# A change to a kernel

A Trainium2 kernel in raw Bass. Each change is traced through the code before it is run; then its result is given, and at the end why.

## The inputs

From the reference program:

~~~python
kernel_name = 'mk_gps_d2_gnn_r32_f79c3d'
~~~

The reference program's inputs, by name, type and shape:

~~~text
x: float32 [625, 256]
src: int32 [20000]
dst: int32 [20000]
L0_gnn_W: float32 [4, 256, 64]
L0_gnn_a_src: float32 [4, 64]
L0_gnn_a_dst: float32 [4, 64]
L0_mix_kln_weight: float32 [8, 1, 32]
L0_mix_kln_bias: float32 [8, 1, 32]
L0_mix_vln_weight: float32 [8, 1, 32]
L0_mix_vln_bias: float32 [8, 1, 32]
L0_ffn_Wr: float32 [256, 8]
L0_ffn_br: float32 [8]
L0_ffn_W1: float32 [8, 256, 256]
L0_ffn_b1: float32 [8, 256]
L0_ffn_g1: float32 [8, 256]
L0_ffn_be1: float32 [8, 256]
L0_ffn_m1: float32 [8, 256]
L0_ffn_v1: float32 [8, 256]
L0_ffn_W2: float32 [8, 256, 256]
L0_ffn_b2: float32 [8, 256]
L0_ffn_g2: float32 [8, 256]
L0_ffn_be2: float32 [8, 256]
L0_ffn_m2: float32 [8, 256]
L0_ffn_v2: float32 [8, 256]
L0_ffn_Wo: float32 [8, 256, 256]
L0_ffn_bo: float32 [8, 256]
L1_gnn_W1: float32 [256, 512]
L1_gnn_b1: float32 [512]
L1_gnn_W2: float32 [512, 512]
L1_gnn_b2: float32 [512]
L1_gnn_W3: float32 [512, 512]
L1_gnn_b3: float32 [512]
L1_gnn_Wfc: float32 [512, 256]
L1_gnn_bfc: float32 [256]
L1_mix_Wq: float32 [256, 8, 256]
L1_mix_bq: float32 [8, 256]
L1_mix_Wk: float32 [256, 8, 256]
L1_mix_bk: float32 [8, 256]
L1_mix_Wv: float32 [256, 8, 256]
L1_mix_bv: float32 [8, 256]
L1_mix_Wo: float32 [8, 256, 256]
L1_mix_bo: float32 [256]
L1_mix_proj: float32 [256, 256]
L1_mix_W1: float32 [256, 256]
L1_mix_bias1: float32 [256]
L1_mix_W2: float32 [256, 256]
L1_mix_bias2: float32 [256]
L1_mix_g1: float32 [256]
L1_mix_beta1: float32 [256]
L1_mix_g2: float32 [256]
L1_mix_beta2: float32 [256]
L1_ffn_router_w1: float32 [256, 128]
L1_ffn_router_b1: float32 [128]
L1_ffn_router_w2: float32 [128, 6]
L1_ffn_router_b2: float32 [6]
L1_ffn_expert_w1: float32 [6, 256, 256]
L1_ffn_expert_b1: float32 [6, 256]
L1_ffn_expert_w2: float32 [6, 256, 256]
L1_ffn_expert_b2: float32 [6, 256]
L1_ffn_expert_w3: float32 [6, 256, 256]
L1_ffn_expert_b3: float32 [6, 256]
~~~

## The kernel

This version passes the check below. Parts that the changes do not touch are left out, as marked.

~~~python
from contextlib import ExitStack
import numpy as np
import concourse.bass as bass
from concourse import mybir
F32 = mybir.dt.float32
F16 = mybir.dt.float16
F32R = mybir.dt.float32r
BF16 = mybir.dt.bfloat16
I32 = mybir.dt.int32
ALU = mybir.AluOpType
ACT = mybir.ActivationFunctionType
AX = mybir.AxisListType
N = 625
R = 125
T = N // R
D = 256
P = 128
KB = D // P
NF = 628
CH = NF // 2
NE = 20000
EP = 125
CHUNKS = NE // EP
BANK = 512
LO = 313
HI = N - LO
FIELD = 12
GROUP = 32
GROUPS = CHUNKS // GROUP
# ... lines 30 to 40 stand in the diff
WQ, WK, WV, WO = range(4)
MH, MO = 8, 32
class Own:
    def __init__(self, eng, sem):
        self.eng, self.sem, self.count = eng, sem, 0
    def add(self, instruction):
        self.count += 1
        instruction.then_inc(self.sem, 1)
    def settle(self):
        self.eng.wait_ge(self.sem, self.count)
class Scope:
    def __init__(self, nc, ctx, part):
        self.nc, self.ctx, self.part = nc, ctx, part
    def sb(self, name, shape, dt=F32):
        return self.ctx.enter_context(self.nc.sbuf_tensor(f"{self.part}_{name}", shape, dt))
    def parts(self, name, shape):
        return self.sb(name + "_hi", shape, F32R), self.sb(name + "_lo", shape, F32R)
    def ps(self, name, shape):
        return self.ctx.enter_context(self.nc.psum_tensor(f"{self.part}_{name}", shape, F32))
    def sem(self, name):
        return self.nc.alloc_semaphore(f"{self.part}_{name}")
def rows(ap):
    return ap.rearrange("(t p) d -> p t d", p=R)
def spread(ap, n):
    return ap.rearrange("(a d) -> a d", a=1).to_broadcast([n, ap.shape[0]])
def halves(ap):
    return ap.rearrange("p (c n) -> p c n", c=2)
def rest(engine, parts, whole, at=()):
    hi, lo = parts
    at = at or slice(None)
# ... lines 71 to 84 left out
def tile_moments(nc, own, w, src, t):
    own.add(nc.vector.bn_stats(w.stats[:, t, :], src[:, t, :]))
def all_moments(nc, own, w):
    own.settle()
    for t in range(T):
        ins = nc.vector.bn_aggr(w.mv[:, t, :], w.stats[:, t, :])
    ins.then_inc(w.var_ready, 1)
def moments(nc, own, w, src):
    for t in range(T):
        tile_moments(nc, own, w, src, t)
    all_moments(nc, own, w)
def standardize(nc, own, w, nth, src, dst, done):
    own.eng.wait_ge(w.rstd_ready, nth + 1)
    for t in range(T):
        nc.vector.tensor_scalar(dst[:, t, :], src[:, t, :], w.mv[:, t, 0:1], w.rstd[:, t:t + 1],
                                ALU.subtract, ALU.mult).then_inc(done, 1)
def normalize(nc, own, w, nth, src, dst, done):
    moments(nc, own, w, src)
    standardize(nc, own, w, nth, src, dst, done)
def deviation(nc, own, w, nth, eps):
    own.eng.wait_ge(w.var_ready, nth + 1)
# ... lines 106 to 112 stand in the diff
        dst_f, src_f = a.sb("dst_f", [EP, CHUNKS]), a.sb("src_f", [EP, CHUNKS])
        in_high, field, column = (a.sb(n, [EP, CHUNKS]) for n in ("in_high", "field", "column"))
# ... lines 115 to 122 stand in the diff
        low, high = a.sb("low", [R, T, LO], I32), a.sb("high", [R, T, LO], I32)
# ... lines 124 to 135 stand in the diff
        consts, zeros = a.sem("consts"), a.sem("zeros")
        earlier_counts = a.sem("earlier_counts")
        hot, src_hot, away_ready, split_edges, hot_used, counted, unloaded, decoded, summed = (
            a.sem(n) for n in ("hot", "src_hot", "away_ready", "split_edges", "hot_used", "counted", "unloaded", "decoded", "summed"))
        vec = a.sem("vec")
# ... lines 141 to 147 stand in the diff
            sp.dma_start(dst_i[:], inp["dst"].rearrange("(p c) -> p c", p=EP)).then_inc(edges_in, 16)
            sp.dma_start(src_i[:], inp["src"].rearrange("(p c) -> p c", p=EP)).then_inc(edges_in, 16)
            sp.dma_start(g.x[:], rows(inp["x"])).then_inc(x_in, 16)
            for k in range(KB):
                sp.dma_start(w_gat[:, k], inp["L0_gnn_W"][:, k * P:(k + 1) * P, :].rearrange("h p o -> p h o")).then_inc(gat_in, 16)
            sp.dma_start(av_src[:].rearrange("p h o -> p (h o)"), spread(inp["L0_gnn_a_src"].rearrange("h o -> (h o)"), R)).then_inc(gat_in, 16)
# ... lines 154 to 159 stand in the diff
            nc.gpsimd.iota(node_no[:], [[1, N + 1]], base=0, channel_multiplier=0,
                           allow_small_or_imprecise_dtypes=True).then_inc(consts, 1)
            nc.gpsimd.memset(g.ones[:], 1.0).then_inc(consts, 1)
            pool_eng.wait_ge(consts, 2)
            nc.gpsimd.affine_select(out=g.ident[:], in_=g.ones[:], compare_op=ALU.is_equal, fill=0.0, base=0,
                                    pattern=[[-1, P]], channel_multiplier=1).then_inc(consts, 1)
# ... lines 166 to 172 stand in the diff
                if n >= 2:
                    pool_eng.wait_ge(summed, n - 1)
                nc.gpsimd.tensor_tensor(total_lo, total_lo, low[:], ALU.add)
# ... lines 176 to 181 stand in the diff
            pool_eng.wait_ge(sq_ready, 1)
            own.add(nc.gpsimd.tensor_single_scalar(var[:], var[:], 1.0 / (MO - 1), ALU.mult))
            own.settle()
# ... lines 185 to 200 stand in the diff
            dve.wait_ge(edges_in, 32)
            own.add(nc.vector.tensor_copy(dst_f[:], dst_i[:]))
# ... lines 203 to 207 left out
            nc.vector.scalar_tensor_tensor(column[:], in_high[:], -float(LO), src_f[:], ALU.mult, ALU.add).then_inc(split_edges, 1)
# ... lines 209 to 223 left out
            def one_hot_group(group):
                one_hots(group, 0)
                with dve.Fori(0, (GROUP - 2) // UNROLL) as i:
                    for j in range(UNROLL):
                        one_hots(group, i * UNROLL + (j + 1), src=j not in SCALAR_HOT)
                one_hots(group, GROUP - 1, last=True)
            def decode(group):
                dve.wait_ge(unloaded, T * (group + 1))
                if group >= 2:
                    dve.wait_ge(summed, group - 1)
                to_low, to_high = (low[:], high[:, :, 0:HI]) if group else (total_lo, total_hi)
                nc.vector.tensor_single_scalar(to_low, packed[:, group % 2], 2 ** FIELD - 1, ALU.bitwise_and)
                nc.vector.tensor_single_scalar(to_high, packed[:, group % 2, :, 0:HI], FIELD, ALU.logical_shift_right).then_inc(decoded, 1)
# ... lines 237 to 242 left out
            heads = g.xn[:].rearrange("p t (h o) -> p t h o", o=MO)
            own.add(nc.vector.tensor_reduce(mean[:], heads, AX.X, ALU.add))
# ... lines 245 to 268 stand in the diff
            decode(3)
            dve.wait_ge(base, 1)
# ... lines 271 to 281 stand in the diff
                with act.Fori(0, BODIES) as body:
                    before = body * PER_BODY + group * BODIES * PER_BODY
                    act.wait_ge(src_hot, before + 1)
                    for n, j in enumerate(SCALAR_HOT):
                        c = body * UNROLL + (j + 1 + GROUP * group)
                        nc.scalar.activation(away[:, n], node_no[:, 0:LO + 1], ACT.Abs, bias=neg_column[:, bass.ds(c, 1)]).then_inc(away_ready, 1)
                    for n, j in enumerate(SCALAR_HOT):
                        i = body * UNROLL + (j + 1)
                        c = i + GROUP * group
                        if group:
                            act.wait_ge(hot_used, i + ((GROUP - 1) * (group - 1) + 1))
                        act.wait_ge(away_ready, before + (n + 1))
                        nc.scalar.activation(hot_src[:, bass.ds(i, 1), :].rearrange("p a n -> p (a n)"), away[:, n], ACT.Relu,
                                             bias=field[:, bass.ds(c, 1)], scale=neg_field[:, bass.ds(c, 1)]).then_inc(src_hot, 1)
            def unload(group):
                for t in range(T):
                    act.wait_ge(counted, T * group + t + 1)
                    if group >= 2:
                        act.wait_ge(decoded, group - 1)
                    nc.scalar.copy(packed[:, group % 2, t], cnt[t][0:R, 0:LO]).then_inc(unloaded, 1)
# ... lines 302 to 304 left out
            nc.scalar.mul(neg_field[:], field[:], -1.0).then_inc(src_hot, 1)
# ... lines 306 to 308 left out
            source_hots(2)
            unload(1)
# ... lines 311 to 318 stand in the diff
                nc.scalar.copy(g.h[:, 2 * i:2 * i + n, :, 0:GO],
                               aux[i][0:R, 0:n * D].rearrange("p (t h o) -> p t h o", t=n, h=GH)).then_inc(h_ready, 1)
            source_hots(3)
# ... lines 322 to 327 stand in the diff
                for b in range(P // MO):
# ... lines 329 to 337 stand in the diff
                for t in range(T):
                    if first and group:
                        pe.wait_ge(unloaded, T * (group - 1) + t + 1)
# ... lines 341 to 346 left out
            def count_group(group):
# ... lines 348 to 362 left out
                pe.wait_ge(hot, GROUP * (group + 1))
# ... lines 364 to 368 left out
            for t in range(T):
                for k in range(KB):
# ... lines 371 to 376 stand in the diff
                for k in range(KB):
                    mm = nc.tensor.matmul(aux[t // 2][0:R, (t % 2) * D:(t % 2 + 1) * D], g.xT[:, k, t * R:(t + 1) * R],
                                          w_gat[:, k].rearrange("p h o -> p (h o)"), start=k == 0, stop=k == KB - 1)
# ... lines 380 to 385 stand in the diff
                for t in range(T):
                    mm = nc.tensor.matmul(aux[k][:, 0:P], key[:, t, k * P:(k + 1) * P], val[:, t, k * P:(k + 1) * P],
# ... lines 388 to 390 left out
            for t in range(T):
                for k in range(KB):
                    at = (t % 2) * D + k * P
# ... lines 394 to 622 stand in the diff
        self.xn, self.x1 = a.sb("xn", [R, T, D]), a.sb("x1", [R, T, D])
        self.xT = a.sb("xT", [P, KB, NF])
        self.edges = a.sb("edges", [R, T, NF])
        self.deg = a.sb("deg", [R, T])
        self.affine = a.sb("affine", [P, 2, len(BATCH_NORM), KB * E0])
        self.stats, self.mv = a.sb("stats", [R, T, 6]), a.sb("mv", [R, T, 2])
        self.rstd, self.minus_half = a.sb("rstd", [R, T]), a.sb("minus_half", [R, T])
# ... lines 630 to 636 stand in the diff
    g.first_w = [a.sb(f"w{m}", [P, KB, D]) for m in range(3)]
    g.first_w_in = a.sem("w_in")
def load_first_weights(sp, inp, g, layer):
    for m, name in enumerate(EXPERT_WEIGHTS[layer]):
        sp.dma_start(g.first_w[m][:], inp[f"L{layer}_ffn_{name}"][0].rearrange("(k p) h -> p k h", p=P)).then_inc(g.first_w_in, 16)
# ... lines 642 to 671 left out
def run_experts(nc, inp, g, layer, nth):
# ... lines 673 to 675 left out
    E = W[0].shape[0]
# ... lines 677 to 679 left out
    with ExitStack() as ctx:
# ... lines 681 to 693 left out
        big, sums, best, second = (a.sb(n, [R, T]) for n in ("big", "sums", "best", "second"))
        gateT = a.sb("gateT", [E, N])
        b3 = a.sb("b3", [E, D])
        par = a.sb("par", [E, 2, D])
# ... lines 698 to 701 left out
        aux = a.ps("aux", [P, BANK])
        par_in, gate_in, w_in = a.sem("par_in"), a.sem("gate_in"), [g.first_w_in, a.sem("w_in1")]
        xn_ready, xt_mm, xt_ready, xt_hi = (a.sem(n) for n in ("xn_ready", "xt_mm", "xt_ready", "xt_hi"))
        order_ready, par_mm, par_ready, rh_mm, rh_ready = (
# ... lines 706 to 710 left out
        vec, pool = a.sem("vec"), a.sem("pool")
        block = ctx.enter_context(nc.Block())
        @block.sync
        def _(sp):
# ... lines 715 to 737 left out
        def _(pool_eng):
# ... lines 739 to 762 left out
        def _(dve):
# ... lines 764 to 798 left out
            def make_gates(source):
                for b in range(BANKS):
                    at = slice(2 * b, min(2 * b + 2, T))
# ... lines 802 to 1008 left out
def run_heads(nc, inp, g, nth):
    H, KD = inp["L1_mix_bq"].shape
# ... lines 1011 to 1024 left out
        xT = a.parts("xT", [P, KB, NF])
# ... lines 1026 to 1040 left out
        aux = a.ps("aux", [P, BANK])
# ... lines 1042 to 1051 left out
        block = ctx.enter_context(nc.Block())
        @block.sync
        def _(sp):
            with sp.Fori(0, H - 1) as h:
                for m in (WK, WQ, WV, WO):
                    sp.wait_ge(w_lo[m], h + 1)
                    load_head_weights(sp, inp, g, h + 1, m)
# ... lines 1059 to 1376 left out
def convolve(nc, inp, g, nth):
    DH = inp["L1_gnn_W2"].shape[0]
# ... lines 1379 to 1381 left out
    with ExitStack() as ctx:
# ... lines 1383 to 1392 left out
        row = a.sb("row", [R, 2, DH])
# ... lines 1394 to 1399 left out
        aux = a.ps("aux", [P, BANK])
# ... lines 1401 to 1406 left out
        block = ctx.enter_context(nc.Block())
# ... lines 1408 to 1428 left out
        def _(pool_eng):
            own = Own(pool_eng, pool)
            nc.gpsimd.memset(attT[:, :, N:NF], 0.0).then_inc(zeros, 1)
            for i in range(4):
                pool_eng.wait_ge(w_hi, i + 1)
                nc.gpsimd.tensor_tensor(wg[i][1][:], raw[i], wg[i][0][:].bitcast(F32), ALU.subtract).then_inc(w_lo, 1)
                if i == 1:
                    deviation(nc, own, g, nth, 1e-6)
            deviation(nc, own, g, nth + 1, 1e-6)
            deviation(nc, own, g, nth + 2, 1e-5)
        @block.vector
        def _(dve):
# ... lines 1441 to 1446 left out
            def hidden_rows(layer):
                def low(t):
# ... lines 1449 to 1463 left out
            def affine(n, scale, shift, out, done):
# ... lines 1465 to 1487 left out
            for b in range(3):
                n = min(2, T - 2 * b)
                dve.wait_ge(ff_mm, b + 1)
                to = g.att[:, 2 * b:2 * b + n]
# ... lines 1492 to 1515 left out
        def _(act):
# ... lines 1517 to 1560 left out
        def _(pe):
# ... lines 1562 to 1622 left out
def store(nc, g, out):
    with ExitStack() as ctx:
        a = Scope(nc, ctx, "store")
        stored = a.sem("stored")
        block = ctx.enter_context(nc.Block())
        @block.sync
        def _(sp):
            sp.dma_start(rows(out), g.x1[:]).then_inc(stored, 16)
            sp.wait_ge(stored, 16)
def gps_two_layers(nc, inp, out):
    with ExitStack() as ctx:
        g = Shared(Scope(nc, ctx, "g"))
        share_first_weights(g, Scope(nc, ctx, "first"))
# ... lines 1636 to 1643 stand in the diff
                share_heads(g, Scope(nc, heads, "first_head"), *inp["L1_mix_bq"].shape)
                run_experts(nc, inp, g, 0, 1)
# ... lines 1646 to 1653 left out
    arrays, inp = {}, {}
# ... lines 1655 to 1657 left out
        inp[name] = nc.dram_tensor(f"in_{name}", value.shape, mybir.dt.from_np(value.dtype), kind="ExternalInput").ap()
# ... lines 1659 to 1661 left out
~~~

## The check

Each version is built for the chip and then run in the instruction-level simulator with its race detector on. The run must end, and the outputs must be finite and agree with the reference within bounds. A version can fail by a data race, a semaphore race, a deadlock, NaN or inf, wrong values, a read of memory that it has not written, or a refusal by the build. The simulator fills memory that was never written with NaN and refuses most reads of bytes that still belong to an earlier tile.

## Change 1, to the kernel above

~~~diff
--- before.py
+++ after.py
@@ -30,11 +30,11 @@
 UNROLL = 10
 SCALAR_HOT = (1, 3, 6, 8)
 BODIES, PER_BODY = (GROUP - 2) // UNROLL, len(SCALAR_HOT)
-assert GROUP * EP < 2 ** FIELD and (GROUP - 2) % UNROLL == 0 and GROUPS * GROUP == CHUNKS
+assert GROUPS == 5 and GROUP * EP < 2 ** FIELD and (GROUP - 2) % UNROLL == 0 and GROUPS * GROUP == CHUNKS
 PASSES = ((0, 0), (1, 0), (0, 1))
 GH, GO = 4, 64
 LEAK = 0.2
-NONE = -1e30
+FAR = 1e30
 BATCH_NORM = ("b", "g", "be", "m", "v")
 E0 = 8
 EXPERT_WEIGHTS = (("W1", "W2", "Wo"), ("expert_w1", "expert_w2", "expert_w3"))
@@ -106,7 +106,7 @@
     own.add(nc.gpsimd.tensor_single_scalar(w.rstd[:], w.mv[:, :, 1], eps, ALU.add))
     own.settle()
     nc.gpsimd.tensor_tensor(w.rstd[:], w.rstd[:], w.minus_half[:], ALU.pow).then_inc(w.rstd_ready, 1)
-def count_edges_and_mix(nc, inp, g):
+def count_mix_and_attend(nc, inp, g):
     with ExitStack() as ctx:
         a = Scope(nc, ctx, "count")
         dst_i, src_i = a.sb("dst_i", [EP, CHUNKS], I32), a.sb("src_i", [EP, CHUNKS], I32)
@@ -115,8 +115,9 @@
         neg_field, neg_column = a.sb("neg_field", [EP, CHUNKS]), a.sb("neg_column", [EP, CHUNKS])
         node_no = a.sb("node_no", [EP, N + 1], F16)
         away = a.sb("away", [EP, len(SCALAR_HOT), LO + 1], F16)
-        hot_dst = a.sb("hot_dst", [EP, GROUP, N + 1], BF16)
-        hot_src = a.sb("hot_src", [EP, GROUP, LO + 1], BF16)
+        dst_space, src_space = a.sb("dst_space", [EP, GROUP * (N + 1) // 2]), a.sb("src_space", [EP, GROUP * (LO + 1) // 2])
+        hot_dst = dst_space[:].bitcast(BF16).rearrange("p (c n) -> p c n", c=GROUP)
+        hot_src = src_space[:].bitcast(BF16).rearrange("p (c n) -> p c n", c=GROUP)
         packed = a.sb("packed", [R, 2, T, LO], I32)
         total = a.sb("total", [R, T, N], I32)
         total_lo, total_hi = total[:, :, 0:LO], total[:, :, LO:N]
@@ -124,12 +125,29 @@
         w_gat = a.sb("w_gat", [P, KB, GH, GO])
         av_src, av_dst = a.sb("av_src", [R, GH, GO]), a.sb("av_dst", [R, GH, GO])
         ln_w = [a.sb(f"mix_ln{i}", [R, D]) for i in range(4)]
-        prod = a.sb("prod", [R, T, GH, GO])
+        work = a.sb("work", [R, 5, T * D])
+        prod = work[:, 0].rearrange("p (t h o) -> p t h o", t=T, h=GH)
+        dev, sq = (work[:, i].rearrange("p (t h o) -> p t h o", t=T, h=MH) for i in (1, 2))
+        key, val = (work[:, i].rearrange("p (t d) -> p t d", t=T) for i in (3, 4))
         mean = a.sb("mean", [R, T, MH])
-        dev, sq = a.sb("dev", [R, T, MH, MO]), a.sb("sq", [R, T, MH, MO])
         var, half = a.sb("var", [R, T, MH]), a.sb("half", [R, T, MH])
-        key, val = a.sb("key", [R, T, D]), a.sb("val", [R, T, D])
         kv = a.sb("kv", [P, KB, P])
+        par = a.sb("par", [2 * len(BATCH_NORM) * E0, D])
+        src_rows = a.sb("src_rows", [R, GH, N])
+        scoreT = a.sb("scoreT", [T, GH, R])
+        dst_leak, nearest = a.sb("dst_leak", [R, T, GH]), a.sb("nearest", [R, T, GH])
+        far = a.sb("far", [R, 1])
+        den = a.sb("den", [R, 2, GH])
+        exponent = a.sb("exponent", [P, 2, KB * E0])
+        source_scores = nc.dram_tensor("source_scores", (GH, T, R), F32, kind="Internal").ap()
+        work_flat = work[:].rearrange("p a d -> p (a d)")
+        spare = [x[:].rearrange("p t d -> p (t d)") for x in (g.x, g.xn)]
+        level = [[work_flat[:, (b * GH + h) * N:(b * GH + h + 1) * N] for h in range(GH)] for b in range(2)]
+        level.append([spare[h // 2][:, h % 2 * N:(h % 2 + 1) * N] for h in range(GH)])
+        weightT = src_space[:, 0:2 * T * GH * R].rearrange("p (b h s j) -> p b h s j", b=2, h=GH, s=T)
+        mask = dst_space[:, 0:2 * N].rearrange("p (b n) -> p b n", b=2)
+        edgesT = dst_space[:, 2 * N:4 * N].rearrange("p (b s j) -> p b s j", b=2, s=T)
+        agg = dst_space[:, 4 * N:4 * N + 2 * D].rearrange("p (b h o) -> p b h o", b=2, h=GH)
         cnt = [a.ps(f"cnt{t}", [P, BANK]) for t in range(T)]
         aux = [a.ps(f"aux{i}", [P, BANK]) for i in range(3)]
         x_in, edges_in, gat_in, mix_in = (a.sem(n) for n in ("x_in", "edges_in", "gat_in", "mix_in"))
@@ -141,7 +159,16 @@
         xn_ready, xt_mm, xt_ready, h_mm, h_ready = (a.sem(n) for n in ("xn_ready", "xt_mm", "xt_ready", "h_mm", "h_ready"))
         dev_ready, sq_ready, kv_in, kv_ready, kv_mm, kv_block, out_mm, base = (
             a.sem(n) for n in ("dev_ready", "sq_ready", "kv_in", "kv_ready", "kv_mm", "kv_block", "out_mm", "base"))
-        dn_ready, pool = a.sem("dn_ready"), a.sem("pool")
+        pool = a.sem("pool")
+        score_ready, score_mm, score_copied, score_out, rows_in = (
+            a.sem(n) for n in ("score_ready", "score_mm", "score_copied", "score_out", "rows_in"))
+        leaked, scaled, edges_ready, mask_ready, edges_mm, edges_turned, maxed, weighted, turned, tails, used, agg_mm, agg_made = (
+            a.sem(n) for n in ("leaked", "scaled", "edges_ready", "mask_ready", "edges_mm", "edges_turned", "maxed", "weighted",
+                               "turned", "tails", "used", "agg_mm", "agg_made"))
+        par_in, par_mm, deg_mm, degrees = (a.sem(n) for n in ("par_in", "par_mm", "deg_mm", "degrees"))
+        AGG_END = GH * (GO + 1)
+        PARS = 2 * len(BATCH_NORM) * E0
+        PAR = 256
         block = ctx.enter_context(nc.Block())
         @block.sync
         def _(sp):
@@ -154,6 +181,15 @@
             sp.dma_start(av_dst[:].rearrange("p h o -> p (h o)"), spread(inp["L0_gnn_a_dst"].rearrange("h o -> (h o)"), R)).then_inc(gat_in, 16)
             for i, n in enumerate(("kln_weight", "kln_bias", "vln_weight", "vln_bias")):
                 sp.dma_start(ln_w[i][:], spread(inp["L0_mix_" + n].rearrange("h a o -> (h a o)"), R)).then_inc(mix_in, 16)
+            load_first_weights(sp, inp, g, 0)
+            for layer in range(2):
+                for i, name in enumerate(BATCH_NORM):
+                    at = (layer * len(BATCH_NORM) + i) * E0
+                    sp.dma_start(par[at:at + E0], inp[f"L0_ffn_{name}{layer + 1}"]).then_inc(par_in, 16)
+            sp.wait_ge(score_copied, 1)
+            sp.dma_start(source_scores.rearrange("h t r -> t h r"), scoreT[:]).then_inc(score_out, 16)
+            sp.wait_ge(score_out, 16)
+            sp.dma_start(src_rows[:].rearrange("p h n -> p (h n)"), spread(source_scores.rearrange("h t r -> (h t r)"), R)).then_inc(rows_in, 16)
         @block.gpsimd
         def _(pool_eng):
             own = Own(pool_eng, pool)
@@ -166,7 +202,6 @@
             nc.gpsimd.memset(kv[:], 0.0).then_inc(zeros, 1)
             nc.gpsimd.memset(g.xT[:, :, N:NF], 0.0).then_inc(zeros, 1)
             nc.gpsimd.memset(g.edges[:, :, N:NF], 0.0).then_inc(zeros, 1)
-            nc.gpsimd.memset(g.edgesT[:, :, N:NF], 0.0).then_inc(zeros, 1)
             nc.gpsimd.memset(g.h[:, :, :, GO:GO + 1], 1.0).then_inc(zeros, 1)
             def add_counts(n):
                 pool_eng.wait_ge(decoded, n + 1)
@@ -176,6 +211,8 @@
                 nc.gpsimd.tensor_tensor(total_hi, total_hi, high[:, :, 0:HI], ALU.add).then_inc(summed, 1)
             own.add(nc.gpsimd.memset(g.minus_half[:], -0.5))
             own.add(nc.gpsimd.memset(half[:], 0.5))
+            own.add(nc.gpsimd.memset(far[:], FAR))
+            own.add(nc.gpsimd.memset(exponent[:], -0.5))
             deviation(nc, own, g, 0, 1e-5)
             pool_eng.wait_ge(xn_ready, T)
             nc.gpsimd.tensor_tensor(g.x1[:], g.x[:], g.xn[:], ALU.add).then_inc(base, 1)
@@ -185,16 +222,28 @@
             own.add(nc.gpsimd.tensor_tensor(var[:], var[:], half[:], ALU.pow))
             own.settle()
             nc.gpsimd.tensor_single_scalar(var[:], var[:], 1e-5, ALU.add).then_inc(dev_ready, 1)
-            pool_eng.wait_ge(dn_ready, 1)
-            pool_eng.wait_ge(mix_in, 64)
-            flat = dev[:].rearrange("p t h o -> p t (h o)")
-            for wt, bias, to in ((ln_w[0], ln_w[1], key), (ln_w[2], ln_w[3], val)):
-                own.add(nc.gpsimd.tensor_tensor(to[:], flat, wt[:].unsqueeze(1).to_broadcast([R, T, D]), ALU.mult))
-            own.settle()
-            for wt, bias, to in ((ln_w[0], ln_w[1], key), (ln_w[2], ln_w[3], val)):
-                nc.gpsimd.tensor_tensor(to[:], to[:], bias[:].unsqueeze(1).to_broadcast([R, T, D]), ALU.add).then_inc(kv_in, 1)
-            for n in range(1, GROUPS - 1):
-                add_counts(n)
+            add_counts(1)
+            add_counts(2)
+            pool_eng.wait_ge(score_ready, 2)
+            nc.gpsimd.tensor_single_scalar(dst_leak[:], g.score_dst[:], -LEAK, ALU.mult).then_inc(leaked, 1)
+            add_counts(3)
+            pool_eng.wait_ge(xt_ready, 1)
+            bias, scale, shift, mean_, var_ = (g.affine[:, :, i] for i in range(len(BATCH_NORM)))
+            own.add(nc.gpsimd.tensor_single_scalar(var_, var_, 1e-3, ALU.add))
+            own.add(nc.gpsimd.tensor_tensor(bias, bias, mean_, ALU.subtract))
+            own.settle()
+            own.add(nc.gpsimd.tensor_tensor(var_, var_, exponent[:], ALU.pow))
+            own.settle()
+            own.add(nc.gpsimd.tensor_tensor(scale, scale, var_, ALU.mult))
+            own.settle()
+            own.add(nc.gpsimd.tensor_tensor(bias, bias, scale, ALU.mult))
+            own.settle()
+            nc.gpsimd.tensor_tensor(bias, bias, shift, ALU.add)
+            pool_eng.wait_ge(degrees, 1)
+            nc.gpsimd.tensor_single_scalar(g.deg[:], g.deg[:], 1.0, ALU.add).then_inc(degrees, 1)
+            pool_eng.wait_ge(degrees, 2)
+            nc.gpsimd.tensor_tensor(g.deg[:], g.deg[:], g.minus_half[:], ALU.pow)
+            deviation(nc, own, g, 1, 1e-5)
         @block.vector
         def _(dve):
             own = Own(dve, vec)
@@ -245,24 +294,32 @@
             own.settle()
             own.add(nc.vector.tensor_single_scalar(mean[:], mean[:], 1.0 / MO, ALU.mult))
             own.settle()
-            own.add(nc.vector.tensor_tensor(dev[:], heads, mean[:].unsqueeze(3).to_broadcast([R, T, MH, MO]), ALU.subtract))
-            own.settle()
-            own.add(nc.vector.tensor_tensor(sq[:], dev[:], dev[:], ALU.mult))
-            own.settle()
-            nc.vector.tensor_reduce(var[:], sq[:], AX.X, ALU.add).then_inc(sq_ready, 1)
+            own.add(nc.vector.tensor_tensor(dev, heads, mean[:].unsqueeze(3).to_broadcast([R, T, MH, MO]), ALU.subtract))
+            own.settle()
+            own.add(nc.vector.tensor_tensor(sq, dev, dev, ALU.mult))
+            own.settle()
+            nc.vector.tensor_reduce(var[:], sq, AX.X, ALU.add).then_inc(sq_ready, 1)
+            one_hot_group(2)
+            decode(1)
             dve.wait_ge(dev_ready, 1)
             own.add(nc.vector.reciprocal(var[:], var[:]))
             own.settle()
-            nc.vector.tensor_tensor(dev[:], dev[:], var[:].unsqueeze(3).to_broadcast([R, T, MH, MO]), ALU.mult).then_inc(dn_ready, 1)
-            one_hot_group(2)
-            decode(1)
+            own.add(nc.vector.tensor_tensor(dev, dev, var[:].unsqueeze(3).to_broadcast([R, T, MH, MO]), ALU.mult))
+            own.settle()
+            dve.wait_ge(mix_in, 64)
+            flat = dev.rearrange("p t h o -> p t (h o)")
+            for wt, bias, to in ((ln_w[0], ln_w[1], key), (ln_w[2], ln_w[3], val)):
+                own.add(nc.vector.tensor_tensor(to, flat, wt[:].unsqueeze(1).to_broadcast([R, T, D]), ALU.mult))
+            own.settle()
+            for wt, bias, to in ((ln_w[0], ln_w[1], key), (ln_w[2], ln_w[3], val)):
+                nc.vector.tensor_tensor(to, to, bias[:].unsqueeze(1).to_broadcast([R, T, D]), ALU.add).then_inc(kv_in, 1)
             dve.wait_ge(h_ready, 3)
             dve.wait_ge(gat_in, 64)
-            for av, to in ((av_src, g.score_src), (av_dst, g.score_dst)):
-                own.add(nc.vector.tensor_tensor(prod[:], g.h[:, :, :, 0:GO], av[:].unsqueeze(1).to_broadcast([R, T, GH, GO]), ALU.mult))
+            for n, (av, to) in enumerate(((av_src, g.score_src), (av_dst, g.score_dst))):
+                own.add(nc.vector.tensor_tensor(prod, g.h[:, :, :, 0:GO], av[:].unsqueeze(1).to_broadcast([R, T, GH, GO]), ALU.mult))
                 own.settle()
-                own.add(nc.vector.tensor_reduce(to[:], prod[:], AX.X, ALU.add))
-                own.settle()
+                nc.vector.tensor_reduce(to[:], prod, AX.X, ALU.add).then_inc(score_ready, 1)
+                dve.wait_ge(score_ready, n + 1)
             one_hot_group(3)
             decode(2)
             one_hot_group(4)
@@ -271,11 +328,68 @@
             for t in range(T):
                 dve.wait_ge(out_mm, min(t // 2 * 2 + 2, T))
                 nc.vector.tensor_tensor(g.x1[:, t], g.x1[:, t], aux[t // 2][0:R, (t % 2) * D:(t % 2 + 1) * D], ALU.add)
-            decode(4)
-            dve.wait_ge(decoded, GROUPS)
-            dve.wait_ge(earlier_counts, 1)
-            nc.vector.tensor_tensor(g.edges[:, :, 0:LO], g.edges[:, :, 0:LO], low[:], ALU.add)
-            nc.vector.tensor_tensor(g.edges[:, :, LO:N], g.edges[:, :, LO:N], high[:, :, 0:HI], ALU.add)
+            last = packed[:, (GROUPS - 1) % 2]
+            def last_counts(t):
+                dve.wait_ge(unloaded, T * (GROUPS - 1) + t + 1)
+                own.add(nc.vector.tensor_single_scalar(low[:, t], last[:, t], 2 ** FIELD - 1, ALU.bitwise_and))
+                own.add(nc.vector.tensor_single_scalar(high[:, t, 0:HI], last[:, t, 0:HI], FIELD, ALU.logical_shift_right))
+                if t == 0:
+                    dve.wait_ge(earlier_counts, 1)
+                own.settle()
+                own.add(nc.vector.tensor_tensor(g.edges[:, t, 0:LO], g.edges[:, t, 0:LO], low[:, t], ALU.add))
+                nc.vector.tensor_tensor(g.edges[:, t, LO:N], g.edges[:, t, LO:N], high[:, t, 0:HI], ALU.add).then_inc(edges_ready, 1)
+            def negated_scores(t):
+                for h in range(GH):
+                    dve.wait_ge(scaled, GH * t + h + 1)
+                    to = level[t % 3][h]
+                    own.add(nc.vector.scalar_tensor_tensor(to, src_rows[:, h], g.score_dst[:, t, h:h + 1], to, ALU.subtract, ALU.min))
+            def maxima(t):
+                dve.wait_ge(mask_ready, t + 1)
+                own.settle()
+                for h in range(GH):
+                    to = level[t % 3][h]
+                    nc.vector.tensor_tensor_reduce(to, to, mask[:, t % 2], 1.0, FAR, ALU.add, ALU.min, nearest[:, t, h:h + 1]).then_inc(maxed, 1)
+            def weigh(t):
+                dve.wait_ge(edges_turned, t + 1)
+                for h in range(GH):
+                    dve.wait_ge(turned, GH * t + h + 1)
+                    nc.vector.tensor_tensor(weightT[:, t % 2, h, 0:4], cnt[h][0:R, 0:4 * R].rearrange("p (s j) -> p s j", s=4),
+                                            edgesT[:, t % 2, 0:4], ALU.mult).then_inc(used, 1)
+                nc.vector.tensor_tensor(weightT[:, t % 2, :, 4], cnt[4][0:R, 0:GH * R].rearrange("p (h j) -> p h j", h=GH),
+                                        edgesT[:, t % 2, 4:5].to_broadcast([R, GH, R]), ALU.mult).then_inc(tails, 1)
+            def finish(t):
+                dve.wait_ge(agg_mm, t + 1)
+                b = t % 2
+                sums = aux[0][0:R, 0:AGG_END].rearrange("p (h o) -> p h o", h=GH)
+                own.add(nc.vector.tensor_single_scalar(den[:, b], sums[:, :, GO], 1e-9, ALU.max))
+                own.settle()
+                own.add(nc.vector.reciprocal(den[:, b], den[:, b]))
+                own.settle()
+                nc.vector.tensor_tensor(agg[:, b], sums[:, :, 0:GO], den[:, b].unsqueeze(2).to_broadcast([R, GH, GO]), ALU.mult).then_inc(agg_made, 1)
+                dve.wait_ge(agg_made, t + 1)
+                to = g.x1[:, t]
+                own.add(nc.vector.scalar_tensor_tensor(to, agg[:, b].rearrange("p h o -> p (h o)"), 0.0, to, ALU.max, ALU.add))
+                own.settle()
+                tile_moments(nc, own, g, g.x1, t)
+            dve.wait_ge(rows_in, 16)
+            for t in range(3):
+                negated_scores(t)
+            last_counts(0)
+            last_counts(1)
+            for t in range(T):
+                maxima(t)
+                if t + 2 < T:
+                    last_counts(t + 2)
+                if t >= 2:
+                    finish(t - 2)
+                if t >= 1:
+                    weigh(t - 1)
+                if t in (2, 3):
+                    negated_scores(t + 1)
+            weigh(T - 1)
+            finish(T - 2)
+            finish(T - 1)
+            all_moments(nc, own, g)
         @block.scalar
         def _(act):
             def source_hots(group):
@@ -311,8 +425,11 @@
             act.wait_ge(xt_mm, 1)
             nc.scalar.copy(g.xT[:, 0, 0:4 * R], aux[0][:, 0:4 * R])
             nc.scalar.copy(g.xT[:, 1, 0:4 * R], aux[2][:, 0:4 * R])
-            nc.scalar.copy(g.xT[:, :, 4 * R:N], aux[1][:, 0:2 * R].rearrange("p (k n) -> p k n", k=KB)).then_inc(xt_ready, 1)
-            act.wait_ge(zeros, 5)
+            act.wait_ge(par_mm, 1)
+            nc.scalar.copy(g.xT[:, :, 4 * R:N], aux[1][:, 0:2 * R].rearrange("p (k n) -> p k n", k=KB))
+            nc.scalar.copy(g.affine[:].rearrange("p l i (k e) -> p k (l i) e", k=KB),
+                           aux[1][:, PAR:PAR + KB * PARS].rearrange("p (k a e) -> p k a e", k=KB, e=E0)).then_inc(xt_ready, 1)
+            act.wait_ge(zeros, 4)
             for i in range(3):
                 n = min(2, T - 2 * i)
                 act.wait_ge(h_mm, min(2 * i + 2, T))
@@ -322,6 +439,8 @@
             unload(2)
             source_hots(4)
             unload(3)
+            act.wait_ge(score_mm, 1)
+            nc.scalar.mul(scoreT[:].rearrange("t h r -> t (h r)"), aux[2][0:T, 0:GH * R], -1.0).then_inc(score_copied, 1)
             act.wait_ge(kv_mm, 2)
             act.wait_ge(zeros, 1)
             for k in range(KB):
@@ -329,9 +448,47 @@
                     q = slice(b * MO, (b + 1) * MO)
                     last = nc.scalar.mul(kv[q, k, q], aux[k][q, q], 1.0 / N)
             last.then_inc(kv_block, 1)
+            def levels(t):
+                if t >= 3:
+                    act.wait_ge(turned, GH * (t - 2))
+                for h in range(GH):
+                    nc.scalar.activation(level[t % 3][h], src_rows[:, h], ACT.Identity, bias=dst_leak[:, t, h:h + 1],
+                                         scale=LEAK).then_inc(scaled, 1)
+            def no_edge(t):
+                act.wait_ge(edges_ready, t + 1)
+                if t >= 2:
+                    act.wait_ge(maxed, GH * (t - 1))
+                nc.scalar.activation(mask[:, t % 2], g.edges[:, t, 0:N], ACT.Relu, bias=far[:], scale=-FAR).then_inc(mask_ready, 1)
+            def turn_edges(t):
+                act.wait_ge(edges_mm, t + 1)
+                if t >= 2:
+                    act.wait_ge(tails, t - 1)
+                nc.scalar.copy(edgesT[:, t % 2, 0:4], aux[2][0:R, 0:4 * R].rearrange("p (s j) -> p s j", s=4))
+                nc.scalar.copy(edgesT[:, t % 2, 4], aux[1][0:R, 0:R]).then_inc(edges_turned, 1)
+            def exponentials(t):
+                for h in range(GH):
+                    act.wait_ge(maxed, GH * t + h + 1)
+                    to = level[t % 3][h]
+                    nc.scalar.activation(to, to, ACT.Exp, bias=nearest[:, t, h:h + 1], scale=-1.0).then_inc(weighted, 1)
+            act.wait_ge(rows_in, 16)
+            act.wait_ge(leaked, 1)
+            for t in range(3):
+                levels(t)
             act.wait_ge(summed, GROUPS - 2)
             nc.scalar.copy(g.edges[:, :, 0:N], total[:]).then_inc(earlier_counts, 1)
             unload(4)
+            no_edge(0)
+            for t in range(T):
+                if t == 0:
+                    no_edge(1)
+                exponentials(t)
+                turn_edges(t)
+                if 1 <= t < T - 1:
+                    no_edge(t + 1)
+                    if t < 3:
+                        levels(t + 2)
+            act.wait_ge(deg_mm, 1)
+            nc.scalar.copy(g.deg[:], aux[1][0:R, 0:T]).then_inc(degrees, 1)
         @block.tensor
         def _(pe):
             def count(group, i, first=False, last=False):
@@ -371,6 +528,10 @@
                     bank, at = (aux[2 * k], t * R) if t < 4 else (aux[1], k * R)
                     mm = nc.tensor.transpose(bank[:, at:at + R], g.xn[:, t, k * P:(k + 1) * P], g.ident[0:R, 0:R])
             mm.then_inc(xt_mm, 1)
+            pe.wait_ge(par_in, 16 * 2 * len(BATCH_NORM))
+            for k in range(KB):
+                mm = nc.tensor.transpose(aux[1][:, PAR + k * PARS:PAR + (k + 1) * PARS], par[:, k * P:(k + 1) * P], g.ident[0:PARS, 0:PARS])
+            mm.then_inc(par_mm, 1)
             pe.wait_ge(xt_ready, 1)
             pe.wait_ge(gat_in, 64)
             for t in range(T):
@@ -380,6 +541,10 @@
                 mm.then_inc(h_mm, 1)
             count_group(2)
             count_group(3)
+            pe.wait_ge(score_ready, 1)
+            for h in range(GH):
+                mm = nc.tensor.transpose(aux[2][0:T, h * R:(h + 1) * R], g.score_src[:, :, h], g.ident[0:R, 0:R])
+            mm.then_inc(score_mm, 1)
             pe.wait_ge(kv_in, 2)
             pe.wait_ge(h_ready, 3)
             for k in range(KB):
@@ -394,229 +559,48 @@
                     mm = nc.tensor.matmul(aux[t // 2][0:R, at:at + P], g.xT[:, k, t * R:(t + 1) * R], kv[:, k], start=True, stop=True)
                 mm.then_inc(out_mm, 1)
             count_group(4)
-def attend(nc, inp, g):
-    with ExitStack() as ctx:
-        a = Scope(nc, ctx, "gat")
-        mask = a.sb("mask", [R, T, NF])
-        diag = a.sb("diag", [R, 3, NF])
-        junk = a.sb("junk", [R, 2, NF])
-        top = a.sb("top", [R, T, GH])
-        above, below, src_leak = a.sb("above", [R, T, GH]), a.sb("below", [R, T, GH]), a.sb("src_leak", [R, T, GH])
-        e_pos, e_neg = a.sb("e_pos", [R, 2, T, NF]), a.sb("e_neg", [R, 2, T, NF])
-        sumsT = a.sb("sumsT", [GO + 1, NF])
-        den = a.sb("den", [R, 2, T])
-        agg = a.sb("agg", [R, 2, T, GO])
-        par = a.sb("par", [E0, 2, len(BATCH_NORM), D])
-        exponent = a.sb("exponent", [P, 2, KB * E0])
-        slot = [a.ps(f"slot{i}", [P, 2, BANK]) for i in range(3)]
-        out = a.ps("agg_ps", [P, 2, BANK])
-        SRC, ABOVE, BELOW = range(3)
-        ORDER = ((SRC, 0), (SRC, 1), (ABOVE, 0), (BELOW, 0), (SRC, 2), (ABOVE, 1), (BELOW, 1), (SRC, 3),
-                 (ABOVE, 2), (BELOW, 2), (ABOVE, 3), (BELOW, 3))
-        assert GH == 4
-        SUMS = (out, out, out, slot[SRC])
-        TURN = (slot[ABOVE], slot[BELOW], out)
-        (turned, copied, degrees, diag_made, row_mm, above_used, below_used, weights, agg_mm, sums_copied, back_mm, agg_used, vec, maxed,
-         leaked, level_ready, par_in, par_mm, par_ready, pool) = (a.sem(n) for n in ("turned", "copied", "degrees", "diag_made", "row_mm", "above_used", "below_used", "weights",
-                                       "agg_mm", "sums_copied", "back_mm", "agg_used", "vec", "maxed", "leaked", "level_ready", "par_in", "par_mm", "par_ready", "pool"))
-        block = ctx.enter_context(nc.Block())
-        @block.sync
-        def _(sp):
-            load_first_weights(sp, inp, g, 0)
-            for layer in range(2):
-                for i, name in enumerate(BATCH_NORM):
-                    sp.dma_start(par[:, layer, i], inp[f"L0_ffn_{name}{layer + 1}"]).then_inc(par_in, 16)
-        @block.gpsimd
-        def _(pool_eng):
-            own = Own(pool_eng, pool)
-            nc.gpsimd.tensor_single_scalar(src_leak[:], g.score_src[:], LEAK, ALU.mult).then_inc(leaked, 1)
-            for i in range(3):
-                nc.gpsimd.memset(diag[:, i, N:NF], 0.0)
-            for n, (kind, h) in enumerate(ORDER):
-                if kind != SRC:
-                    pool_eng.wait_ge(level_ready, h + 1)
-                if n >= 3:
-                    pool_eng.wait_ge(row_mm, n - 2)
-                score = (g.score_src, above, below)[kind]
-                nc.gpsimd.tensor_tensor(diag[:, n % 3, 0:N].rearrange("p (t j) -> p t j", t=T),
-                                        g.ident[0:R, 0:R].unsqueeze(1).to_broadcast([R, T, R]),
-                                        score[:, :, h:h + 1].to_broadcast([R, T, R]), ALU.mult).then_inc(diag_made, 1)
-            own.add(nc.gpsimd.memset(exponent[:], -0.5))
-            pool_eng.wait_ge(par_ready, 1)
-            bias, scale, shift, mean, var = (g.affine[:, :, i] for i in range(len(BATCH_NORM)))
-            own.add(nc.gpsimd.tensor_single_scalar(var, var, 1e-3, ALU.add))
-            own.add(nc.gpsimd.tensor_tensor(bias, bias, mean, ALU.subtract))
-            own.settle()
-            own.add(nc.gpsimd.tensor_tensor(var, var, exponent[:], ALU.pow))
-            own.settle()
-            own.add(nc.gpsimd.tensor_tensor(scale, scale, var, ALU.mult))
-            own.settle()
-            own.add(nc.gpsimd.tensor_tensor(bias, bias, scale, ALU.mult))
-            own.settle()
-            nc.gpsimd.tensor_tensor(bias, bias, shift, ALU.add)
-            pool_eng.wait_ge(degrees, T)
-            nc.gpsimd.tensor_single_scalar(g.deg[:], g.deg[:], 1.0, ALU.add).then_inc(degrees, 1)
-            pool_eng.wait_ge(degrees, T + 1)
-            nc.gpsimd.tensor_tensor(g.deg[:], g.deg[:], g.minus_half[:], ALU.pow)
-            deviation(nc, own, g, 1, 1e-5)
-        @block.tensor
-        def _(pe):
-            def turn_edges():
+            def edges_to_sources(t):
+                pe.wait_ge(edges_ready, t + 1)
+                if t:
+                    pe.wait_ge(edges_turned, t)
                 for s in range(T):
-                    if s >= 3:
-                        pe.wait_ge(copied, s - 2)
-                    for t in range(T):
-                        to = TURN[s % 3][0:R, t // 4, (t % 4) * R:(t % 4 + 1) * R]
-                        mm = nc.tensor.transpose(to, g.edges[:, t, s * R:(s + 1) * R], g.ident[0:R, 0:R])
+                    to = aux[2][0:R, s * R:(s + 1) * R] if s < 4 else aux[1][0:R, 0:R]
+                    mm = nc.tensor.transpose(to, g.edges[:, t, s * R:(s + 1) * R], g.ident[0:R, 0:R])
+                mm.then_inc(edges_mm, 1)
+            def weights_to_sources(t):
+                for h in range(GH):
+                    pe.wait_ge(weighted, GH * t + h + 1)
+                    if t:
+                        pe.wait_ge(used, GH * (t - 1) + h + 1)
+                    elif h == 0:
+                        pe.wait_ge(unloaded, T * GROUPS)
+                    if t and h == 0:
+                        pe.wait_ge(tails, t)
+                    for s in (4, 0, 1, 2, 3):
+                        to = cnt[h][0:R, s * R:(s + 1) * R] if s < 4 else cnt[4][0:R, h * R:(h + 1) * R]
+                        mm = nc.tensor.transpose(to, level[t % 3][h][:, s * R:(s + 1) * R], g.ident[0:R, 0:R])
                     mm.then_inc(turned, 1)
-            def row(kind, h):
-                n = ORDER.index((kind, h))
-                pe.wait_ge(diag_made, n + 1)
-                if kind == SRC:
-                    if h:
-                        pe.wait_ge(maxed, T * h)
-                elif h == 0:
-                    pe.wait_ge(copied, T)
-                else:
-                    pe.wait_ge(above_used if kind == ABOVE else below_used, T * h)
-                for c in range(2):
-                    mm = nc.tensor.matmul(slot[kind][0:R, c, 0:CH], g.ones[0:R, 0:R], diag[:, n % 3, c * CH:(c + 1) * CH],
-                                          start=True, stop=True)
-                mm.then_inc(row_mm, 1)
-            def aggregate(h):
-                if h == GH - 1:
-                    pe.wait_ge(maxed, T * GH)
-                elif h:
-                    pe.wait_ge(agg_used, h)
-                for s in range(T):
-                    pe.wait_ge(weights, T * h + s + 1)
-                    for c in range(2):
-                        mm = nc.tensor.matmul(SUMS[h][0:GO + 1, c, 0:CH], g.h[:, s, h, :], e_pos[:, h % 2, s, c * CH:(c + 1) * CH],
+            def aggregate(t):
+                if t:
+                    pe.wait_ge(agg_made, t)
+                pe.wait_ge(tails, t + 1)
+                for h in range(GH):
+                    for s in range(T):
+                        mm = nc.tensor.matmul(aux[0][0:R, h * (GO + 1):(h + 1) * (GO + 1)], weightT[:, t % 2, h, s], g.h[:, s, h, :],
                                               start=s == 0, stop=s == T - 1)
                 mm.then_inc(agg_mm, 1)
-            def turn_back(h):
-                pe.wait_ge(sums_copied, h + 1)
-                for t in range(T):
-                    mm = nc.tensor.transpose(SUMS[h][0:R, 0, t * (GO + 1):(t + 1) * (GO + 1)], sumsT[:, t * R:(t + 1) * R],
-                                             g.ident[0:GO + 1, 0:GO + 1])
-                mm.then_inc(back_mm, 1)
-            row(*ORDER[0])
-            turn_edges()
-            for kind, h in ORDER[1:4]:
-                row(kind, h)
-            pe.wait_ge(par_in, 16 * 2 * len(BATCH_NORM))
-            for layer in range(2):
-                for i in range(len(BATCH_NORM)):
-                    for k in range(KB):
-                        at = ((layer * len(BATCH_NORM) + i) * KB + k) * E0
-                        mm = nc.tensor.transpose(out[:, 0, at:at + E0], par[:, layer, i, k * P:(k + 1) * P], g.ident[0:E0, 0:E0])
-            mm.then_inc(par_mm, 1)
-            for kind, h in ORDER[4:7]:
-                row(kind, h)
-            pe.wait_ge(par_ready, 1)
-            aggregate(0)
-            for kind, h in ORDER[7:10]:
-                row(kind, h)
-            turn_back(0)
-            aggregate(1)
-            for kind, h in ORDER[10:]:
-                row(kind, h)
-            turn_back(1)
-            aggregate(2)
-            turn_back(2)
-            aggregate(3)
-            turn_back(3)
-        @block.scalar
-        def _(act):
+            for t in range(T):
+                edges_to_sources(t)
+                weights_to_sources(t)
+                if t:
+                    aggregate(t - 1)
+            pe.wait_ge(edges_turned, T)
             for s in range(T):
-                act.wait_ge(turned, s + 1)
-                nc.scalar.copy(g.edgesT[:, s, 0:4 * R], TURN[s % 3][0:R, 0, 0:4 * R])
-                nc.scalar.copy(g.edgesT[:, s, 4 * R:N], TURN[s % 3][0:R, 1, 0:R]).then_inc(copied, 1)
-            def exponentials(h):
-                if h >= 2:
-                    act.wait_ge(agg_mm, h - 1)
-                for kind, e, score, done in ((ABOVE, e_pos, g.score_src, above_used), (BELOW, e_neg, src_leak, below_used)):
-                    act.wait_ge(row_mm, ORDER.index((kind, h)) + 1)
-                    for s in range(T):
-                        nc.scalar.activation(halves(e[:, h % 2, s]), slot[kind][0:R, :, 0:CH], ACT.Exp,
-                                             bias=score[:, s, h:h + 1]).then_inc(done, 1)
-            def copy_sums(h):
-                act.wait_ge(agg_mm, h + 1)
-                if h:
-                    act.wait_ge(back_mm, h)
-                nc.scalar.copy(halves(sumsT[:]), SUMS[h][0:GO + 1, :, 0:CH]).then_inc(sums_copied, 1)
-            act.wait_ge(leaked, 1)
-            exponentials(0)
-            act.wait_ge(par_mm, 1)
-            nc.scalar.copy(g.affine[:].rearrange("p l i e -> p (l i e)"), out[:, 0, 0:2 * len(BATCH_NORM) * KB * E0]).then_inc(par_ready, 1)
-            exponentials(1)
-            copy_sums(0)
-            exponentials(2)
-            copy_sums(1)
-            exponentials(3)
-            act.wait_ge(maxed, T * GH)
-            for s in range(T):
-                nc.scalar.activation(mask[:, s], g.edgesT[:, s], ACT.Identity, accum_out=g.deg[:, s:s + 1]).then_inc(degrees, 1)
-            copy_sums(2)
-            copy_sums(3)
-        @block.vector
-        def _(dve):
-            own = Own(dve, vec)
-            own.add(nc.vector.tensor_scalar(mask[:], g.edges[:], 0.0, NONE, ALU.is_equal, ALU.mult))
-            own.settle()
-            def levels(h):
-                dve.wait_ge(row_mm, ORDER.index((SRC, h)) + 1)
-                for t in range(T):
-                    n = T * h + t
-                    if n >= 2:
-                        dve.wait_ge(maxed, n - 1)
-                    nc.vector.tensor_tensor_reduce(halves(junk[:, n % 2]), halves(mask[:, t]), slot[SRC][0:R, :, 0:CH],
-                                                   1.0, NONE, ALU.add, ALU.max, top[:, t, h:h + 1]).then_inc(maxed, 1)
-                dve.wait_ge(maxed, T * (h + 1))
-                best, score = top[:, :, h], g.score_dst[:, :, h]
-                own.add(nc.vector.scalar_tensor_tensor(best, best, 0.1 * NONE, best, ALU.is_gt, ALU.mult))
-                own.settle()
-                own.add(nc.vector.tensor_tensor(best, best, score, ALU.add))
-                own.settle()
-                own.add(nc.vector.scalar_tensor_tensor(best, best, LEAK, best, ALU.mult, ALU.max))
-                own.settle()
-                nc.vector.tensor_tensor(above[:, :, h], score, best, ALU.subtract)
-                nc.vector.scalar_tensor_tensor(below[:, :, h], score, LEAK, best, ALU.mult, ALU.subtract).then_inc(level_ready, 1)
-            def weigh(h):
-                dve.wait_ge(copied, T)
-                for s in range(T):
-                    dve.wait_ge(above_used, T * h + s + 1)
-                    dve.wait_ge(below_used, T * h + s + 1)
-                    b = h % 2
-                    own.add(nc.vector.tensor_tensor(e_pos[:, b, s], e_pos[:, b, s], e_neg[:, b, s], ALU.max))
-                    own.settle()
-                    nc.vector.scalar_tensor_tensor(e_pos[:, b, s], e_pos[:, b, s], 1.0, g.edgesT[:, s], ALU.min, ALU.mult).then_inc(weights, 1)
-            def finish(h):
-                dve.wait_ge(back_mm, h + 1)
-                b = h % 2
-                sums = SUMS[h][0:R, 0, 0:T * (GO + 1)].rearrange("p (t o) -> p t o", t=T)
-                own.add(nc.vector.tensor_single_scalar(den[:, b], sums[:, :, GO], 1e-9, ALU.max))
-                own.settle()
-                own.add(nc.vector.reciprocal(den[:, b], den[:, b]))
-                own.settle()
-                nc.vector.tensor_tensor(agg[:, b], sums[:, :, 0:GO], den[:, b].unsqueeze(2).to_broadcast([R, T, GO]), ALU.mult).then_inc(agg_used, 1)
-                dve.wait_ge(agg_used, h + 1)
-                to = g.x1[:, :, h * GO:(h + 1) * GO]
-                own.add(nc.vector.scalar_tensor_tensor(to, agg[:, b], 0.0, to, ALU.max, ALU.add))
-            levels(0)
-            levels(1)
-            weigh(0)
-            levels(2)
-            weigh(1)
-            finish(0)
-            levels(3)
-            weigh(2)
-            finish(1)
-            weigh(3)
-            finish(2)
-            finish(3)
-            own.settle()
-            moments(nc, own, g, g.x1)
+                for d in range(T):
+                    mm = nc.tensor.matmul(aux[1][0:R, s:s + 1], g.edges[:, d, s * R:(s + 1) * R], g.ones[0:R, 0:1],
+                                          start=d == 0, stop=d == T - 1)
+            mm.then_inc(deg_mm, 1)
+            aggregate(T - 1)
 class Shared:
     def __init__(self, a):
         self.ident, self.ones = a.sb("ident", [P, P]), a.sb("ones", [P, P])
@@ -630,7 +614,6 @@
         self.var_ready, self.rstd_ready = a.sem("var_ready"), a.sem("rstd_ready")
 def share_attention(g, a):
     g.x = a.sb("x", [R, T, D])
-    g.edgesT = a.sb("edgesT", [R, T, NF])
     g.h = a.sb("h", [R, T, GH, GO + 1])
     g.score_src, g.score_dst = a.sb("score_src", [R, T, GH]), a.sb("score_dst", [R, T, GH])
 def share_first_weights(g, a):
@@ -1636,8 +1619,7 @@
         with nc.cleanup_on_exit():
             with ExitStack() as early:
                 share_attention(g, Scope(nc, early, "early"))
-                count_edges_and_mix(nc, inp, g)
-                attend(nc, inp, g)
+                count_mix_and_attend(nc, inp, g)
         with ExitStack() as layer1:
             share_layer1(g, Scope(nc, layer1, "layer1"))
             with ExitStack() as heads:
~~~

### Trace

1. Hunks in diff order.
- Constants: `assert GROUPS == 5` is added and `NONE` becomes `FAR`.
- Allocation: `dst_space` and `src_space` now back `hot_dst` and `hot_src`. `work` backs `prod, dev, sq, key, val`. `level`, `weightT`, `mask`, `edgesT` and `agg` alias old space.
- Semaphores: `dn_ready` goes and about twenty come in.
- SP: first weights, `par`, and the score trip through DRAM.
- Pool: `zeros` drops from 5 to 4 increments, and `far`, `exponent`, `dst_leak`, affine and degrees are added.
- DVE: key/value work moves here, followed by `last_counts`, `maxima`, `weigh`, `finish`.
- ACT: affine copy, `levels`, `no_edge`, `turn_edges`, `exponentials`.
- PE: `par` and score transposes, `edges_to_sources`, `weights_to_sources`, `aggregate`, degrees.
- The `attend` block and `g.edgesT` are removed.

2. Space. The count scope holds about 156,000 bytes: `dst_space` 40,064, `src_space` 20,096, `work` 25,600, `packed`, `total` and `low`/`high` about 37,540, `src_rows` 10,000, and the rest about 22,600. The shared tensors add about 46,300 (`edges` 12,560, `xn` and `x1` 10,240, `x` 5,120, `h` 5,200, first weights 6,144 and others). The total of about 202,300 lies more than 10,000 below the about 212,800 usable. PSUM is 5 `cnt` banks and 3 `aux`, exactly 8.

3. `zeros`. The remaining memsets are `kv`, `g.xT`, `g.edges`, `g.h`, which makes 4, and `act.wait_ge(zeros, 4)` matches. The later wait for 1 is already met.

4. `par` in `aux[1]`. The xT pieces take columns 0:250 and `PAR` puts 160 columns at 256:416. ACT may read `aux[0]` and `aux[2]` while PE writes `aux[1]`: different banks. ACT reads `aux[1]` only after `act.wait_ge(par_mm, 1)`. PE waits for `par_in` 160, the full total of ten DMAs. Row `(layer*5+i)*8+e` agrees with the `(l i) e` view.

5. Score path. `score_src` is transposed into `aux[2]` rows 0:5 after `score_ready` 1, which follows `h_ready` 3, so the old h rows have been copied. Does `out_mm` for t=4 overwrite `aux[2]` before ACT reads it? The line between the kv and out matmuls is left out. ACT issues the score copy before `kv_block`, and `kv` cannot be read correctly without that wait. SP waits `score_copied`, stores, waits `score_out` 16 before reading back, as the Trainium skill's DMA page requires for dependent DMAs. The flat order h, t, r gives column t*R+r.

6. Are aliased bytes still wanted when `levels(0..2)` write? Level 0 is floats 0:2500 of `work`, level 1 is 2500:5000, touching `prod`, `dev`, `sq`, `key`; `val` begins at 5120. ACT has passed `kv_mm` 2 and `leaked`, which follows `score_ready` 2. Level 2 takes 1250 of 1280 floats in `g.x` and `g.xn`; Pool's `base` add precedes `leaked`, DVE's reads of `heads` precede `score_ready`, and PE's transposes precede `xt_mm`. All readers are done.

7. `dst_space`. Mask 0:1250, edgesT 1250:2500, agg 2500:3012 in floats cover chunks 0 to 9 of `hot_dst`. `no_edge(0)` needs `edges_ready` 1, then `unloaded` 21, then `counted` 21. PE may still be on the last chunk for t=1..4. That chunk starts at float 31*313 = 9703, clear of 3012, and matmuls complete in program order. `weightT` reaches float 5000 and does touch chunk 31 of `hot_src` (4867 on), but `weigh` needs `turned`, which PE issues after `count_group(4)`.

8. `last_counts(0)` writes `low` before waiting for `earlier_counts`. Could Pool still read `low` from `add_counts(3)`? Its first wait is `unloaded` 21, and ACT raises that in `unload(4)` after `act.wait_ge(summed, GROUPS - 2)`. Three `add_counts` make 3, so the write is ordered.

9. Arithmetic. `src_rows` is -s and `levels` gives -0.2(s+d). The min with -s-d is the negated leaky ReLU. The mask is relu(FAR - FAR*e): 1e30 for e=0, 0 for e=1 and above, with both constants fp32. Adding gives 1e30 off the edges, and min gives minus the row maximum. `Exp` of nearest - level is at most 1 on edges and 0 elsewhere; an empty row gives exp(0)=1, later times zero edges. No inf appears.

10. Level slots. `levels(3)` reuses slot 0 after `turned` 4, `levels(4)` slot 1 after `turned` 8. `negated_scores(3)` waits `scaled` 13..16. `maxima` settles first. `no_edge(2)` waits `maxed` 4, so mask slot 0 is free.

11. PE and PSUM. At t=0, `unloaded` 25 frees `cnt`. At t=1, head h waits `used` h+1, and `tails` 1 protects `cnt[4]`. `edges_to_sources(t)` waits `edges_turned` t before rewriting `aux[1]` and `aux[2]`. The first one follows DVE's x1 additions through `edges_ready`. `aggregate(t)` waits `agg_made` t before rewriting `aux[0]`, 260 columns; its four groups run one after another, so a start that clears the bank's bits breaks no open sum. Degrees use `aux[1]` after `edges_turned` 5. No bank has two engines at once.

12. `weightT` slots. `weigh(2)` in trip 3 rewrites slot 0 after `finish(1)` waited `agg_mm` 2. The last, `weigh(4)`, follows `finish(2)` with `agg_mm` 3, and `aggregate(2)` was the last reader. ACT's `edgesT` slot waits `tails` t-1.

13. Deadlock test. Trip 0: DVE `maxima(0)` needs `no_edge(0)`, which needs `last_counts(0)` only. Trip 2: `finish(0)` needs `aggregate(0)`, after `weights_to_sources(1)`, which needs exponentials(1) and `weigh(0)` from trip 1. `maxima(2)` needs `no_edge(2)`, after `turn_edges(1)`, which needs `edges_mm` 2; PE reaches it after `turned` 4. Trip 4: `no_edge(4)` follows `turn_edges(3)`, needing `tails` 2, already given in trip 2. The end: `turn_edges(4)` needs `tails` 3 from trip 3, and `weigh(4)` follows. Earlier, Pool's `add_counts(1)` waits `decoded` 2, now issued before DVE's `dev_ready` wait, while Pool raises `dev_ready` before that. No cycle forms.

14. Same-engine reads. `exponent` is covered by Pool's settle inside `deviation`. `finish` settles between den, reciprocal, x1 and moments. x1 additions lack increments, but later settled DVE work covers them in order. `degrees` goes 1 by ACT, then 2 by Pool, and only those can meet each wait. `var_ready` reaches 2 once. Each DVE instruction has at most one PSUM tensor input.

15. Orientation. `cnt[h]` holds [source, s, destination], as does `edgesT`; the matmul gives [destination, 65]. Degrees contract over destinations, as the removed accumulation over `edgesT` did.

16. Unseen matters are any remaining use of `NONE` in left-out lines and the size-changing `bitcast(BF16)`; neither printed line shows a failure. The riskiest new access is `weightT` over the one-hot chunks, closed by `dve.wait_ge(turned, GH * t + h + 1)`, since PE issues those transposes after `count_group(4)`. The forecast is a pass.

Verdict before the run: it passes the check (chance of passing: 79 in 100).

### Result

The version passed the check. It also gave the right result on a Trainium2 chip.

## Why change 1 passed

A near version failed with a data race:

~~~text
PsumBankConflict: PSUM bank conflict (core 0): Activation READ(count_aux1) and the earlier PE WRITE(count_aux1) both use PSUM bank 6, partitions 0-31, and nothing orders them: the earlier instruction is PE instruction #332 and engine Activation is only synchronized with PE instructions through #330.
Prior Instruction I-3430 :  PE Matmult out=[dt.float32@count_aux1_set+336:[[512, 128], [1, 80]]] in=[dt.float32@g_ident_set:[[128, 80], [1, 80]], dt.float32@count_par_set+128:[[256, 80], [1, 128]]] start_tensor_calc=True stop_tensor_calc=True is_transpose=True tile_size=(128, 128) tile_position=(0, 0)  update:S[count_par_mm]++1
[cut]
~~~

From that version to this one:

~~~diff
--- before.py
+++ after.py
@@ -426,6 +426,6 @@
             nc.scalar.copy(g.xT[:, 0, 0:4 * R], aux[0][:, 0:4 * R])
             nc.scalar.copy(g.xT[:, 1, 0:4 * R], aux[2][:, 0:4 * R])
+            act.wait_ge(par_mm, 1)
             nc.scalar.copy(g.xT[:, :, 4 * R:N], aux[1][:, 0:2 * R].rearrange("p (k n) -> p k n", k=KB))
-            act.wait_ge(par_mm, 1)
             nc.scalar.copy(g.affine[:].rearrange("p l i (k e) -> p k (l i) e", k=KB),
                            aux[1][:, PAR:PAR + KB * PARS].rearrange("p (k a e) -> p k a e", k=KB, e=E0)).then_inc(xt_ready, 1)
~~~

The easiest place to break is `aux[1]` in the new batch-norm path. PE puts the last xT pieces in its columns 0:250, raises `xt_mm`, then, once `par_in` reaches 160, transposes `par` into columns 256:416. `xt_mm` therefore covers only the first set of writes. ACT's copy of columns 0:250 touches other addresses, but the same bank.

The line that keeps it right is `act.wait_ge(par_mm, 1)` in front of both `aux[1]` copies. The near version had it between them. Its message names an Activation read of `count_aux1` against PE #332, whose output starts at 336, which is `PAR + PARS` (256 + 80): the k=1 `par` transpose, the one that raises `par_mm`. ACT was synchronized only through #330, likely the last xT transpose, the one that raises `xt_mm`. The ACT instruction is not printed; the xT copy is the `aux[1]` read that the moved wait newly covers.

The deciding rule comes from the Trainium skill's PSUM page and the message alike: two engines must not use one bank and quadrant at once, disjoint columns included. The copies of `aux[0]` and `aux[2]` may run earlier because they are other banks. The printed waits also order most of the other reuses of space and banks; a few, such as PE's wait between the kv and out matmuls, stand in left-out lines. This version passed the simulator and was right on a chip; the near version on a chip is not run.

The trace in hindsight. Step 4 decided it: it separates `aux[1]` from the other two banks and names `par_mm` as the wait before any read of it, exactly what the near version lacked. The recounts agree: columns 256:416, `par_in` 160, `unloaded` 21 and 25, `scaled` 13..16, float 9703 for the last `hot_dst` chunk, 260 columns in `aux[0]`.

Step 5 inferred the `kv_block` wait on PE from left-out lines, and step 7 relied on unseen ordering within the last count group. The pass supports both. It also settles step 16's doubts about leftover uses of `NONE` and the size-changing `bitcast(BF16)`. Step 16 ranked `weightT` as riskiest, whereas the near version broke at `aux[1]`.

To carry over. When a change adds PE writes to a PSUM bank that already holds other results, check that every ScalarE or VectorE read of that bank and quadrant, even of older disjoint columns, is ordered against each of the added writes: it either waits for that write or is finished before PE starts it.
